# A change to a kernel

A Trainium2 kernel in raw Bass. Each change is traced through the code before it is run; then its result is given, and at the end why.

## The inputs

From the reference program:

~~~python
kernel_name = 'mk_recurrent_d2_jaxref_r8_86a2d3'
~~~

The reference program's inputs, by name, type and shape:

~~~text
L0_attn_x: float32 [8, 512, 128]
L0_attn_ln_w: float32 [4, 128]
L0_attn_ln_b: float32 [4, 128]
L0_attn_log_dt: float32 [4, 128]
L0_attn_A_re_log: float32 [4, 128, 32]
L0_attn_A_im: float32 [4, 128, 32]
L0_attn_C_re: float32 [4, 128, 32]
L0_attn_C_im: float32 [4, 128, 32]
L0_attn_D_skip: float32 [4, 128]
L0_attn_W_out: float32 [4, 256, 128]
L0_attn_b_out: float32 [4, 256]
L0_ffn_weight_fp8: float32 [128, 128]
L0_ffn_bias: float32 [128]
L0_ffn_input_scale: float32 [1]
L0_ffn_weight_scale: float32 [1]
L1_attn_time_decay: float32 [128, 1]
L1_attn_time_first: float32 [128, 1]
L1_attn_time_mix: float32 [1, 1, 128]
L1_attn_Wk: float32 [128, 128]
L1_attn_Wv: float32 [128, 128]
L1_attn_Wr: float32 [128, 128]
L1_attn_Wo: float32 [128, 128]
L1_ffn_gate_w: float32 [8, 128]
L1_ffn_shared_gate: float32 [256, 128]
L1_ffn_shared_up: float32 [256, 128]
L1_ffn_shared_down: float32 [128, 256]
L1_ffn_r_gate: float32 [8, 256, 128]
L1_ffn_r_up: float32 [8, 256, 128]
L1_ffn_r_down: float32 [8, 128, 256]
~~~

## The kernel

This version passes the check below. Parts that the changes do not touch are left out, as marked.

~~~python
from contextlib import ExitStack
import numpy as np
import concourse.bass as bass
from concourse import mybir
P = 128
ARENA = 30656
B, T, H = 8, 512, 128
C = T // P
NL, NM = 4, 32
NSMALL, NBIG = 32, 16
NPOW = NSMALL + NBIG
QH = 16
NQ = H // QH
NK = 3
E, F = 8, 256
NT = 40
REGION = B * T + P
XROW = H + 1
FMAX8 = 448.0
EPS = 1e-5
TWO_PI = 6.283185
LN2_HI = 0.693145751953125
LN2_LO = float(np.log(2) - 0.693145751953125)
ROUND = 12582912.0
CW = 4 * NK * P + T + P
ALU = mybir.AluOpType
ACT = mybir.ActivationFunctionType
AX = mybir.AxisListType.X
F32, BF16, I32, U32 = mybir.dt.float32, mybir.dt.bfloat16, mybir.dt.int32, mybir.dt.uint32
def ds(i, n=1):
    return bass.ds(i, n)
def build(nc, d):
    with ExitStack() as ctx:
        def sb(name, shape, dt=F32):
            return ctx.enter_context(nc.sbuf_tensor(name, shape, dt))
        def pb(name, shape):
            return ctx.enter_context(nc.psum_tensor(name, shape, F32))
        def sem(name):
            return ctx.enter_context(nc.semaphore(name))
        const = sb("const", [P, CW])
        ident = sb("ident", [P, P])
        spectra = sb("spectra", [P, NL, C, NK, H])
        ln_bias_response = sb("ln_bias_response", [P, NL, T])
# ... lines 44 to 63 left out
            def __init__(self, at):
                self.at = at
            def __call__(self, *shape):
                n = int(np.prod(shape))
                v = arena[:, self.at:self.at + n]
                self.at += n
                assert self.at <= ARENA
                if len(shape) == 1:
                    return v
                names = [chr(97 + i) for i in range(len(shape))]
                return v.rearrange(f"p ({' '.join(names)}) -> p {' '.join(names)}",
                                   **dict(zip(names, shape)))
# ... lines 76 to 97 left out
        NBIAS = NL * 2 * H + H
# ... lines 99 to 112 left out
        prod = cut(2, C, H)
# ... lines 114 to 121 left out
        tmps, at = [None], 0
        for dist in range(1, C):
# ... lines 124 to 193 left out
        zbank = pb("zbank", [P, NK, T])
        glbank = pb("glbank", [P, 2, T])
        ybank = [pb("ybank0", [P, T]), pb("ybank1", [P, T])]
        xbank = pb("xbank", [P, T])
        x_sorted = nc.dram_tensor("x_sorted", [E * REGION + P, XROW], F32).ap()
        y_routed = nc.dram_tensor("y_routed", [B * T + NT * P, H], F32).ap()
# ... lines 200 to 225 left out
        resp_ready = sem("resp_ready")
# ... lines 227 to 232 left out
        q8T_ready = sem("q8T_ready")
        ffn_psum = sem("ffn_psum")
        ffn_tanh = sem("ffn_tanh")
        g0_ready = sem("g0_ready")
        lstats = sem("lstats")
        lrstd = sem("lrstd")
        zn_ready = sem("zn_ready")
        z_ready = sem("z_ready")
        conv_step = sem("conv_step")
        y_psum = sem("y_psum")
        y_ready = sem("y_ready")
        glu_psum = sem("glu_psum")
        glu_tanh = sem("glu_tanh")
        glu_ready = sem("glu_ready")
        h_ready = sem("h_ready")
        zero_ready = sem("zero_ready")
        blanks_out = sem("blanks_out")
        routed_in = sem("routed_in")
        x_again_in = sem("x_again_in")
# ... lines 252 to 254 left out
        nstats = sem("nstats")
        nrstd = sem("nrstd")
# ... lines 257 to 298 left out
        routed_back = [sem(f"routed_back_{b}") for b in range(B)]
        tot_ready = sem("tot_ready")
        tot_silu = sem("tot_silu")
        gated = sem("gated")
        final_step = sem("final_step")
        dcols = sem("dcols")
        RSTD = 11
        WKV = 7
        PLACE = 12
        CONV = 7
        block = ctx.enter_context(nc.Block())
        PIECES = [(l, k) for l in range(1, NL) for k in range(NK + 1)]
        NPIECED = len(PIECES) // 2
        assert NPIECED == B - 2
        def pieces_at(n):
            return PIECES[2 * n:2 * n + 1], PIECES[2 * n + 1:2 * n + 2]
        def before_vbd(eng, q):
            eng.wait_ge(v_ready, 2 * (q + 1))
            if q >= 2:
                eng.wait_ge(taps_psum, q - 1)
        par = {}
        def k_par(k):
            return par["u"]
        def run_steps(eng, step, rstd0=None):
            if rstd0:
                for n in range(2):
                    rstd0(n)
            for k in range(4):
                par["u"] = k % 2
                step(k, k < 2, False)
            with eng.Fori(2, NL * B // 2 - 1) as i:
                for u in range(2):
                    par["u"] = u
                    step(2 * i + u, False, False)
            for k in range(NL * B - 2, NL * B + 2):
                par["u"] = k % 2
                step(k, False, True)
        def run_batches(eng, batch):
            batch(0, 0)
            batch(1, 1)
            with eng.Fori(1, B // 2 - 1) as i:
                for u in range(2):
                    batch(2 * i + u, u)
            batch(B - 2, 0)
            batch(B - 1, 1)
        def follows(n, ahead):
            return not isinstance(n, int) or n + ahead < B
        def run_tiles(eng, step):
            def at(k, u, rounds):
                step(k, u, lambda back: rounds * 2 + (u - back) // 4)
            for k in range(8):
                at(k, k, 0)
            with eng.Fori(1, NT // 8) as i:
                for u in range(8):
                    at(8 * i + u, u, i)
            for k in range(NT, NT + 4):
                at(k, k - NT, NT // 8)
        def live(k, back):
            return not isinstance(k, int) or 0 <= k - back < NT
        def at_least(n, v):
            return not isinstance(n, int) or n >= v
        @block.sync
        def _(sp):
# ... lines 362 to 365 left out
            sp.dma_start(const[:, :], d["const"]).then_inc(const_in, 16)
            sp.dma_start(ident[:, :], d["ident"]).then_inc(const_in, 16)
            sp.dma_start(ln_w_rows[:, :, :], d["ln_w"].partition_broadcast(P)).then_inc(rows_in, 16)
            sp.dma_start(d_row, d["d_skip"]).then_inc(rows_in, 16)
# ... lines 370 to 385 left out
            for e in range(0, E, 2):
                row = sp.value_load(blank_row[0:1, e:e + 1], min_val=0, max_val=E * REGION - P)
                sp.dma_start(x_sorted[ds(row, P), :], blank[:, :]).then_inc(blanks_out, 16)
            sp.wait_ge(blanks_out, 16 * (E + 1))
            for u in range(2):
                sp.wait_ge(scattered[u], 16 * C * B // 2)
            for k in range(NT):
                row = sp.value_load(tile_row[0:1, k:k + 1], min_val=0, max_val=E * REGION)
                if k >= 4:
                    sp.wait_ge(tile_turned, k - 3)
                    sp.wait_ge(ids_ready, 2 * (k - 3))
                sp.dma_start(xtok[:, k % 4, :], x_sorted[ds(row, P), :]).then_inc(tiles_in[k % 4], 16)
            for u in range(4):
                sp.wait_ge(stored[u], 16 * NT // 4)
# ... lines 400 to 407 left out
        def _(pool):
# ... lines 409 to 439 left out
            def turns_of(q):
                u = q % 2
                if q >= 2:
                    pool.wait_ge(part_ready, 2 * (q - 1))
                for j, (lo, n) in enumerate(((0, NSMALL), (NSMALL, NBIG))):
                    rate = small[:, 3 + j, QH * q:QH * (q + 1)]
                    pool.tensor_tensor(turns[:, u, :, lo:lo + n],
                                       rate.unsqueeze(2).broadcast_to([P, QH, n]),
                                       iota[:, lo:lo + n].unsqueeze(1).broadcast_to([P, QH, n]),
                                       ALU.mult).then_inc(turns_ready, 1)
# ... lines 450 to 452 left out
            for q in range(NQ):
# ... lines 454 to 457 left out
                pool.tensor_tensor(vbd_im[:, q % 2, :, :, :], v_im[:, q % 2, :, :].unsqueeze(2).broadcast_to(shape),
                                   cols[:, 11:11 + NL].unsqueeze(1).unsqueeze(3).broadcast_to(shape),
                                   ALU.mult).then_inc(vbd_im_ready, 1)
            def rstd(stat, done, n, u):
                even, odd = stats[:, u, :, 1], stats[:, u, :, 4]
                even2, odd2 = stats[:, u, :, 2], stats[:, u, :, 5]
                r = [rs[:, u, m, :] for m in range(8)]
                w = RSTD * n
                pool.wait_ge(stat, C * (n + 1))
                pool.tensor_tensor(r[2], even, odd, ALU.add).then_inc(done, 1)
                pool.tensor_tensor(r[3], even, odd, ALU.subtract).then_inc(done, 1)
                pool.tensor_tensor(r[4], even2, odd2, ALU.add).then_inc(done, 1)
                pool.wait_ge(done, w + 3)
                pool.tensor_tensor(r[5], r[3], r[3], ALU.mult).then_inc(done, 1)
                pool.wait_ge(done, w + 4)
                pool.tensor_tensor(r[6], r[5], pconst[:, 1, :], ALU.mult).then_inc(done, 1)
                pool.wait_ge(done, w + 5)
                pool.tensor_tensor(r[7], r[6], r[4], ALU.add).then_inc(done, 1)
                pool.wait_ge(done, w + 6)
                pool.tensor_tensor(r[3], r[7], pconst[:, 2, :], ALU.add).then_inc(done, 1)
                pool.wait_ge(done, w + 7)
                pool.tensor_tensor(r[4], r[3], pconst[:, 0, :], ALU.pow).then_inc(done, 1)
                pool.wait_ge(done, w + 8)
                pool.tensor_tensor(r[5], r[4], r[2], ALU.mult).then_inc(done, 1)
                pool.tensor_tensor(r[0], r[4], pconst[:, 3, :], ALU.mult).then_inc(done, 1)
                pool.wait_ge(done, w + 9)
                pool.tensor_tensor(r[1], r[5], pconst[:, 4, :], ALU.mult).then_inc(done, 1)
            with pool.Fori(0, B // 2) as i:
                for u in range(2):
                    rstd(xstats, xrstd, 2 * i + u, u)
            def first_residual(n):
                pool.wait_ge(h_ready, B + (NL - 1) * B + n + 1)
                if at_least(n, 1):
                    pool.wait_ge(x1_step, 2 * n)
                else:
                    pool.wait_ge(x_again_in, 16)
                hb, gb, xb = (t[:, n, :, :] if isinstance(n, int) else t[:, ds(n), :, :].squeeze(1) for t in (h, g0, x1))
                sgc = sg.rearrange("p (c h) -> p c h", c=C)
                pool.tensor_tensor(sgc, hb, gb, ALU.mult).then_inc(x1_step, 1)
                pool.wait_ge(x1_step, 2 * n + 1)
                pool.tensor_tensor(xb, xb, sgc, ALU.add).then_inc(x1_step, 1)
            def step(k, first, last):
                if not last:
                    rstd(lstats, lrstd, k + 2, k_par(k))
                if not first:
                    n = k - 2
                    pool.wait_ge(glu_ready, n + 1)
                    hb = h[:, ds(n % B), :, :].squeeze(1) if not isinstance(n, int) else h[:, n % B, :, :]
                    pool.tensor_tensor(hb, hb, prod[:, k_par(k), :, :], ALU.add).then_inc(h_ready, 1)
                if last and k < NL * B:
                    first_residual(k - (NL * B - 2))
                if last and 0 <= k - (NL * B - 1) < 2:
                    rstd(nstats, nrstd, k - (NL * B - 1), (k - (NL * B - 1)) % 2)
            run_steps(pool, step, rstd0=lambda n: rstd(lstats, lrstd, n, n % 2))
            def scaled(n, u):
                pool.wait_ge(mx_tanh, n + 1)
                pool.tensor_tensor(sc[:, u, 1, :], sc[:, u, 0, :], pconst[:, 5, :], ALU.mult).then_inc(sc_ready, 1)
                pool.wait_ge(sc_ready, 2 * n + 1)
                pool.tensor_tensor(sc[:, u, 1, :], sc[:, u, 1, :], pconst[:, 5, :], ALU.add).then_inc(sc_ready, 1)
                pool.wait_ge(sc_ready, 2 * n + 2)
                if at_least(n, 2):
                    pool.wait_ge(scattered[u], 16 * C * (n // 2))
                    pool.wait_ge(xs_ready, 2 * (n - 1))
                pool.tensor_tensor(xs[:, u, :, 0:H], xn1[:, u, :, :],
                                   sc[:, u, 1, :].unsqueeze(2).broadcast_to([P, C, H]), ALU.mult).then_inc(xs_ready, 1)
                pool.tensor_tensor(xs[:, u, :, H], id_f[:, ds(n * C, C)], pconst[:, 6, :], ALU.mult).then_inc(xs_ready, 1)
            def scatter(n, u):
                pool.wait_ge(place_step, PLACE * (n + 1))
                pool.wait_ge(xs_ready, 2 * (n + 1))
                for c in range(C):
                    pool.indirect_dma_start(x_sorted, bass.IndirectOffsetOnAxis(ap=slot[:, u, c:c + 1], axis=0),
                                            xs[:, u, c, :], None).then_inc(scattered[u], 16)
            first_residual(2)
            scaled(0, 0)
            for n in range(B):
                u = n % 2
                if n + 2 < B:
                    rstd(nstats, nrstd, n + 2, u)
                scatter(n, u)
                if n + 1 < B:
                    scaled(n + 1, 1 - u)
                pool.wait_ge(wkv_step, WKV * (n + 1))
# ... lines 540 to 551 left out
        def _(act):
# ... lines 553 to 564 left out
            def evacuate_taps(q):
                u = q % 2
                bank = (zbank if u == 0 else glbank)[0:NSMALL, 0:2, :]\
                    .rearrange("p a (h l d j) -> p (l d) (a h) j", l=NL, d=C, j=C, h=QH // 2)
                act.wait_ge(taps_psum, q + 1)
                for j in range(C):
                    out = taps[NSMALL * j:NSMALL * (j + 1), :, :, QH * q:QH * (q + 1)]\
                        .rearrange("p l d h -> p (l d) h")
                    nc.scalar.copy(out, bank[:, :, :, j]).then_inc(taps_ready, 1)
            def real_blocks(q):
                before_vbd(act, q)
                for l in range(NL):
                    rows = slice(NM * l, NM * (l + 1))
                    nc.scalar.copy(vbd_re[rows, q % 2, :, l, :], v_re[rows, q % 2, :, :]).then_inc(vbd_re_ready, 1)
            act.wait_ge(rows_in, 48)
            for q in range(NQ):
# ... lines 581 to 594 left out
            def take_piece(l, k):
                if k < NK:
                    act.wait_ge(spec_psum, NK * l + k + 1)
                    nc.scalar.copy(spectra[:, l, :, k, :], zbank[:, k, :].rearrange("p (d h) -> p d h", d=C))\
                        .then_inc(spec_ready, 1)
                else:
                    act.wait_ge(resp_psum, l + 1)
                    act.activation(ln_bias_response[:, l, :], ybank[1][:, :], ACT.Identity,
                                   scale=cols[:, l:l + 1]).then_inc(resp_ready, 1)
            def normalize(out, src, u, done):
                for c in range(C):
                    act.activation(out[:, c, :], src[:, c, :], ACT.Identity, scale=rs[:, u, 0, c:c + 1],
                                   bias=rs[:, u, 1, c:c + 1]).then_inc(done[c == C - 1], 1)
            def x_norm_of(n, u):
                act.wait_ge(xrstd, RSTD * (n + 1))
                normalize(h[:, ds(n), :, :].squeeze(1), x_in[:, ds(n), :, :].squeeze(1), u, (x_norm, h_ready))
            def make_zn(n, u):
                act.wait_ge(lrstd, RSTD * (n + 1))
                if not isinstance(n, int) or n >= 2:
                    act.wait_ge(z_ready, n - 1)
                hb = h[:, ds(n % B), :, :].squeeze(1) if not isinstance(n, int) else h[:, n % B, :, :]
                normalize(zn[:, u, :, :], hb, u, (zn_ready, zn_ready))
            def x_part(n, u, more, pieces=((), ())):
                if more:
                    x_norm_of(n + 1, 1 - u)
                else:
                    make_zn(0, 0)
                act.wait_ge(q8_turned, n + 1)
                nc.scalar.copy(q8T[:, u, :], ybank[0][:, :]).then_inc(q8T_ready, 1)
                for piece in pieces[0]:
                    take_piece(*piece)
                act.wait_ge(ffn_psum, n + 1)
                act.activation(th8[:, u, :, :], xbank[:, :].rearrange("p (c h) -> p c h", c=C),
                               ACT.Tanh).then_inc(ffn_tanh, 1)
                for piece in pieces[1]:
                    take_piece(*piece)
            act.wait_ge(kgen_idle, 1)
            x_norm_of(0, 0)
            for k in range(NK + 1):
                take_piece(0, k)
            for n in range(NPIECED):
                x_part(n, n % 2, True, pieces_at(n))
            x_part(B - 2, 0, True)
            x_part(B - 1, 1, False)
            def step(k, first, last):
                u = k_par(k)
                if not last or k + 1 < NL * B:
                    make_zn(k + 1, 1 - u)
                if not (isinstance(k, int) and (k < 1 or k > NL * B)):
                    n = k - 1
                    act.wait_ge(y_psum, n + 1)
                    if not (isinstance(n, int) and n < 2):
                        act.wait_ge(glu_psum, n - 1)
                    act.activation(y[:, 1 - u, :], ybank[1 - u][:, :], ACT.Gelu_apprx_tanh).then_inc(y_ready, 1)
                if not first:
                    n = k - 2
                    act.wait_ge(glu_psum, n + 1)
                    if not (isinstance(n, int) and n < 2):
                        act.wait_ge(glu_ready, n - 1)
                    act.activation(th[:, u, :, :],
                                   glbank[:, :, :].rearrange("p a (c o) -> p (a c) o", c=2)[:, :, H:2 * H],
                                   ACT.Tanh, scale=0.5).then_inc(glu_tanh, 1)
            run_steps(act, step)
            def norm1(n, u):
                act.wait_ge(nrstd, RSTD * (n + 1))
                if at_least(n, 2):
                    act.wait_ge(xs_ready, 2 * (n - 1))
                normalize(xn1[:, u, :, :], x1[:, ds(n), :, :].squeeze(1), u, (xn1_ready, xn1_ready))
            def take_turned(n, u):
                act.wait_ge(xn1_turned, n + 1)
                nc.scalar.copy(xT[:, u, :], ybank[0][:, :]).then_inc(xT_ready, 1)
            def best_tanh(n, u):
                act.wait_ge(place_step, PLACE * n + 2)
                act.activation(sc[:, u, 0, :], mx[:, u, :], ACT.Tanh, scale=0.5).then_inc(mx_tanh, 1)
            def take_outputs(n):
                act.wait_ge(down_psum, n + 1)
                nc.scalar.copy(fo[:, ds(n), :, :].squeeze(1), xbank[:, :].rearrange("p (c h) -> p c h", c=C))\
                    .then_inc(fo_ready, 1)
                act.wait_ge(attn_psum, n + 1)
                nc.scalar.copy(sa[:, ds(n), :, :].squeeze(1), ybank[1][:, :].rearrange("p (c h) -> p c h", c=C))\
                    .then_inc(sa_ready, 1)
# ... lines 676 to 680 left out
            def second(n, u):
# ... lines 682 to 685 left out
                if at_least(n, 1):
                    act.wait_ge(rw_ready, n)
                act.activation(tr, zbank[:, 2, :], ACT.Tanh, scale=0.5).then_inc(tr_ready, 1)
                def gate_tanh(f):
                    act.wait_ge(gu_psum, 2 * n + f + 1)
                    if f or at_least(n, 1):
                        act.wait_ge(ffn_step, 2 * (2 * n + f))
                    act.activation(tg, glbank[:, 0, :], ACT.Tanh, scale=0.5).then_inc(tg_ready, 1)
# ... lines 694 to 706 left out
            for e in range(1, E, 2):
                row = act.value_load(blank_row[0:1, e:e + 1], min_val=0, max_val=E * REGION - P)
                act.dma_start(x_sorted[ds(row, P), :], blank[:, :]).then_inc(blanks_out, 16)
            def step(k, u, quarter):
                if live(k, 1):
                    n = k - 1
                    act.wait_ge(gur_psum, n + 1)
                    if at_least(n, 2):
                        act.wait_ge(hr_ready, n - 1)
                    act.activation(sil[:, (u - 1) % 2, :], glbank[:, (u - 1) % 2, 0:F], ACT.Silu).then_inc(sil_ready, 1)
                if live(k, 4):
                    n = k - 4
                    act.wait_ge(y_r_psum, n + 1)
                    if at_least(n, 4):
                        act.wait_ge(stored[u % 4], 16 * quarter(4))
                    nc.scalar.copy(ytok[:, u % 4, :], (xbank[:, 0:P] if u % 2 else zbank[:, 2, 0:P])).then_inc(ytok_ready, 1)
            run_tiles(act, step)
            for b in range(B):
# ... lines 725 to 727 left out
        def _(pe):
# ... lines 729 to 744 left out
            def piece_of(l, k):
                pe.wait_ge(tapsw_ready, l + 1)
                if k < NK:
                    if l >= 1:
                        pe.wait_ge(spec_ready, NK * (l - 1) + k + 1)
                    pe.matmul(zbank[:, k, :], ker[:, k, :], taps_w[:, l, :, :], start=True, stop=False)
                    pe.matmul(zbank[:, k, H:T], ker2[:, k, :], taps_w[:, l, 0:C - 1, :],
                              start=False, stop=True).then_inc(spec_psum, 1)
                else:
                    if l >= 1:
                        pe.wait_ge(resp_ready, l)
                    for c in range(C):
                        mm = pe.matmul(ybank[1][:, c * P:T], taps[:, l, c, :], tri[:, 0:T - c * P],
                                       start=(c == 0), stop=(c == C - 1))
                    mm.then_inc(resp_psum, 1)
# ... lines 760 to 763 left out
            def x_part(n, u, past, pieces=((), ())):
                pe.wait_ge(q8_ready, 6 * (n + 1))
                if past:
                    pe.wait_ge(q8T_ready, n)
                for c in range(C):
                    mm = pe.transpose(ybank[0][:, c * P:(c + 1) * P], q8r[:, u, c * P:(c + 1) * P], ident[:, :])
                mm.then_inc(q8_turned, 1)
                for piece in pieces[0]:
                    piece_of(*piece)
                pe.wait_ge(q8T_ready, n + 1)
                if past:
                    pe.wait_ge(g0_ready, n)
                pe.matmul(xbank[:, :], ones3[:, :], b_ffn.unsqueeze(1).broadcast_to([3, C, H]), start=True, stop=False)
                for c in range(C):
                    mm = pe.matmul(xbank[:, c * H:(c + 1) * H], q8T[:, u, c * P:(c + 1) * P], w8[:, :],
                                   start=False, stop=(c == C - 1))
                mm.then_inc(ffn_psum, 1)
                for piece in pieces[1]:
                    piece_of(*piece)
            for n in range(B):
                x_part(n, n % 2, n > 0, pieces_at(n))
            def step(k, first, last):
                u = k_par(k)
                if not (isinstance(k, int) and k >= NL * B):
                    pe.wait_ge(zn_ready, C * (k + 1))
                    if not (isinstance(k, int) and k < 1):
                        pe.wait_ge(conv_step, CONV * k - 3)
                    for m in range(NK):
                        mm = pe.matmul(zbank[:, m, :], fwd[m], zn[:, u, :, :], start=True, stop=True)
                    mm.then_inc(z_ready, 1)
                if not (isinstance(k, int) and (k < 1 or k > NL * B)):
                    n = k - 1
                    pe.wait_ge(conv_step, CONV * (n + 1))
                    if not (isinstance(n, int) and n < 2):
                        pe.wait_ge(y_ready, n - 1)
                    resp = ln_bias_response[:, ds(n // B), :].squeeze(1) if not isinstance(n, int) \
                        else ln_bias_response[:, n // B, :]
                    pe.matmul(ybank[1 - u][:, :], ident[:, :], resp, start=True, stop=False)
                    for c in range(C):
                        for m in range(NK):
                            mm = pe.matmul(ybank[1 - u][:, c * P:(c + 1) * P], acc[:, 1 - u, m, c * H:(c + 1) * H],
                                           inv[:, m, :], start=False, stop=(c == C - 1 and m == NK - 1))
                    mm.then_inc(y_psum, 1)
                if not first:
                    n = k - 2
                    pe.wait_ge(y_ready, n + 1)
                    if not (isinstance(n, int) and n < 1):
                        pe.wait_ge(glu_ready, n)
                    dyn = not isinstance(n, int)
                    wg = w_glu[:, ds(n // B), :].squeeze(1) if dyn else w_glu[:, n // B, :]
                    bg = b_glu[:, ds(n // B), :].broadcast_to([3, 2, 2 * H]) if dyn \
                        else b_glu[:, n // B:n // B + 1, :].broadcast_to([3, 2, 2 * H])
                    for a in range(2):
                        pe.matmul(glbank[:, a, :], ones3[:, :], bg, start=True, stop=False)
                        for c in range(2):
                            mm = pe.matmul(glbank[:, a, c * 2 * H:(c + 1) * 2 * H],
                                           y[:, u, (2 * a + c) * P:(2 * a + c + 1) * P], wg,
                                           start=False, stop=(c == 1))
                    mm.then_inc(glu_psum, 1)
            run_steps(pe, step)
            def turn(n, u):
                pe.wait_ge(xn1_ready, C * (n + 1))
                if at_least(n, 1):
                    pe.wait_ge(place_step, PLACE * n - 4)
                for c in range(C):
                    mm = pe.transpose(ybank[0][:, c * P:(c + 1) * P], xn1[:, u, c, :], ident[:, :])
                mm.then_inc(xn1_turned, 1)
            def logits(n, u):
                pe.wait_ge(xT_ready, n + 1)
                for c in range(C):
                    mm = pe.matmul(ybank[0][:, c * E:(c + 1) * E], xT[:, u, c * P:(c + 1) * P], w_gate[:, :],
                                   start=True, stop=True)
                mm.then_inc(logit_psum, 1)
            def kvr(n):
                pe.wait_ge(xm_step, 2 * (n + 1))
                if at_least(n, 1):
                    pe.wait_ge(wkv_step, WKV * (n - 1) + 1)
                    pe.wait_ge(tr_ready, n)
                for m in range(3):
                    mm = pe.matmul(zbank[:, m, :], w_attn[:, m, :], xm, start=True, stop=True)
                mm.then_inc(kvr_psum, 1)
# ... lines 845 to 860 left out
            def ranks(n):
                pe.wait_ge(place_step, PLACE * n + 6)
                rank = ybank[0][:, C * E:2 * C * E]
                pe.matmul(rank, strict16[:, :], oh16[:, :], start=True, stop=False)
                for c in range(1, C):
                    pe.matmul(rank[:, c * E:], ones16[:, :], oh16[:, 0:(C - c) * E], start=False, stop=False)
                pe.matmul(rank, ones16[:, :], cum16[:, :].unsqueeze(1).broadcast_to([P, C, E]),
                          start=False, stop=True).then_inc(rank_psum, 1)
            turn(0, 0)
            pe.wait_ge(w_half, 2)
# ... lines 871 to 876 left out
                def gate_up(f):
                    if f or at_least(n, 1):
                        pe.wait_ge(ffn_step, 2 * (2 * n + f))
                    for m in range(2):
                        mm = pe.matmul(glbank[:, m, :], w_sgu[:, m, f * P:(f + 1) * P], xT[:, u, :],
                                       start=True, stop=True)
                    mm.then_inc(gu_psum, 1)
# ... lines 884 to 904 left out
            def step(k, u, quarter):
                def expert(back):
                    if u - back not in loaded:
                        loaded[u - back] = pe.value_load(tile_e[0:1, ds(k - back)], min_val=0, max_val=E - 1)
                    return loaded[u - back]
                if u == 0:
                    loaded.clear()
                e_up = expert(1) if live(k, 1) else None
                e_down = expert(4) if live(k, 4) else None
                if live(k, 0):
                    pe.wait_ge(tiles_in[u % 4], 16 * (quarter(0) + 1))
                    if at_least(k, 2):
                        pe.wait_ge(tile_copied, k - 1)
                    pe.transpose(zbank[:, u % 2, 0:P], xtok[:, u % 4, 0:H], ident[:, :]).then_inc(tile_turned, 1)
                if live(k, 4):
                    n, e = k - 4, e_down
                    pe.wait_ge(hT_ready, n + 1)
                    if at_least(n, 2):
                        pe.wait_ge(ytok_ready, n - 1)
                    out = xbank[:, 0:P] if u % 2 else zbank[:, 2, 0:P]
                    for f in range(2):
                        mm = pe.matmul(out, hT_r[:, u % 2, f * P:(f + 1) * P],
                                       routed[:, ds(e * (2 * H) + E * 2 * F + f * H, H)], start=(f == 0), stop=(f == 1))
                    mm.then_inc(y_r_psum, 1)
                if live(k, 3):
                    n, v = k - 3, (u - 3) % 2
                    pe.wait_ge(hr_ready, n + 1)
                    if at_least(n, 2):
                        pe.wait_ge(hT_ready, n - 1)
                    for f in range(2):
                        mm = pe.transpose(ybank[v][:, f * P:(f + 1) * P], h_r[:, v, f * P:(f + 1) * P], ident[:, :])
                    mm.then_inc(hr_turned, 1)
                if live(k, 1):
                    n, v, e = k - 1, (u - 1) % 2, e_up
                    pe.wait_ge(tile_copied, n + 1)
                    if at_least(n, 2):
                        pe.wait_ge(hr_ready, n - 1)
                    pe.matmul(glbank[:, v, :], xt_r[:, v, :], routed[:, ds(e * (2 * F), 2 * F)],
                              start=True, stop=True).then_inc(gur_psum, 1)
            run_tiles(pe, step)
        @block.vector
        def _(dve):
            links = [0]
            def link(ins):
                links[0] += 1
                ins.then_inc(dve_chain, 1)
                dve.wait_ge(dve_chain, links[0])
            def tt(o, a, b, op):
                link(dve.tensor_tensor(o, a, b, op))
            def ts(o, a, s1, s2, op0, op1=None):
                link(dve.tensor_scalar(o, a, s1, s2, op0) if op1 is None
                     else dve.tensor_scalar(o, a, s1, s2, op0, op1))
            def stt(o, a, s, b, op0, op1):
                link(dve.scalar_tensor_tensor(out=o, in0=a, scalar=s, in1=b, op0=op0, op1=op1))
            S = [small[:, i, :] for i in range(22)]
            dt, alpha, ea, em1, s1, s2 = S[5], S[6], S[7], S[8], S[9], S[10]
            beta, c_re, c_im = raw[:, 2, :], raw[:, 3, :], raw[:, 4, :]
            def exact_exp(x, lo, n):
                k, rem, p, s = [small[:, lo + n * m:lo + n * (m + 1), :] for m in range(4)]
                ts(rem, x, -87.0, 88.0, ALU.max, ALU.min)
                ts(k, rem, float(np.log2(np.e)), ROUND, ALU.mult, ALU.add)
                ts(k, k, -ROUND, None, ALU.add)
                stt(rem, k, -LN2_HI, rem, ALU.mult, ALU.add)
                stt(rem, k, -LN2_LO, rem, ALU.mult, ALU.add)
                ts(s.bitcast(I32), k, 127.0, 2.0 ** 23, ALU.add, ALU.mult)
                ts(p, rem, 1.0 / 5040, None, ALU.mult)
                for c in (1.0 / 720, 1.0 / 120, 1.0 / 24, 1.0 / 6, 0.5, 1.0):
                    stt(p, p, c, rem, ALU.add, ALU.mult)
                return p, s
# ... lines 974 to 1021 left out
            def reduce_turns(q):
                u = q % 2
                dve.wait_ge(turns_ready, 2 * (q + 1))
                if q >= 2:
                    dve.wait_ge(sines_ready, 2 * (q - 1))
                ts(apart[:, u, :, :], turns[:, u, :, :], ROUND, -ROUND, ALU.add, ALU.add)
                dve.tensor_tensor(part[:, u, :, :], turns[:, u, :, :], apart[:, u, :, :], ALU.subtract).then_inc(part_ready, 1)
                dve.wait_ge(part_ready, 2 * q + 1)
                dve.tensor_scalar(apart[:, u, :, :].bitcast(I32), part[:, u, :, :].bitcast(I32), 0x7FFFFFFF, None,
                                  ALU.bitwise_and).then_inc(part_ready, 1)
# ... lines 1032 to 1044 left out
                def coef(x):
                    return x[:, QH * q:QH * (q + 1)].unsqueeze(2).broadcast_to([P, QH, NBIG])
# ... lines 1047 to 1083 left out
            def norm_stats(src, u, done):
                for c in range(C):
                    dve.bn_stats(stats[:, u, c, :], src[:, c, :]).then_inc(done, 1)
            def quantize(n, u, past):
# ... lines 1088 to 1090 left out
                dve.wait_ge(x_norm, (C - 1) * (n + 1))
                dve.wait_ge(h_ready, n + 1)
                xn = h[:, ds(n), :, :].squeeze(1).rearrange("p c h -> p (c h)")
                dve.tensor_scalar(q8, xn, idle[:, 2:3], FMAX8, ALU.mult, ALU.min).then_inc(q8_ready, 1)
# ... lines 1095 to 1103 left out
                dve.wait_ge(q8_ready, w + 5)
                dve.tensor_tensor(q8r[:, u, :], q8, q8s, ALU.subtract).then_inc(q8_ready, 1)
            def gate0(n, u):
                dve.wait_ge(ffn_tanh, n + 1)
                dve.scalar_tensor_tensor(out=g0[:, ds(n), :, :].squeeze(1), in0=th8[:, u, :, :], scalar=1.0,
                                         in1=xbank[:, :].rearrange("p (c h) -> p c h", c=C),
                                         op0=ALU.add, op1=ALU.mult).then_inc(g0_ready, 1)
            def layer_stats(n, u):
                if not isinstance(n, int) or n >= 2:
                    dve.wait_ge(zn_ready, C * (n - 1))
                dve.wait_ge(h_ready, n + 1)
                hb = h[:, ds(n % B), :, :].squeeze(1) if not isinstance(n, int) else h[:, n % B, :, :]
                norm_stats(hb, u, lstats)
            def x_part(n, u, more, past):
                quantize(n, u, past)
                if more:
                    norm_stats(x_in[:, ds(n + 2), :, :].squeeze(1), u, xstats)
                else:
                    layer_stats(n - (B - 2), u)
                if past:
                    gate0(n - 1, 1 - u)
            dve.wait_ge(x_in_s, 16)
            for u in range(2):
                norm_stats(x_in[:, u, :, :], u, xstats)
            x_part(0, 0, True, False)
            x_part(1, 1, True, True)
            with dve.Fori(1, B // 2 - 1) as i:
                for u in range(2):
                    x_part(2 * i + u, u, True, True)
            x_part(B - 2, 0, False, True)
            x_part(B - 1, 1, False, True)
            gate0(B - 1, 1)
            def step(k, first, last):
                u = k_par(k)
                dyn = not isinstance(k, int)
                if dyn or k < NL * B:
                    w = CONV * k
                    dve.wait_ge(z_ready, k + 1)
                    if dyn or k >= 2:
                        dve.wait_ge(y_psum, k - 1)
                    if dyn or k >= 1:
                        dve.wait_ge(conv_step, w)
                    for dist in range(C):
                        n = C - dist
                        sp_d = spectra[:, ds(k // B), dist, :, :].squeeze(1) if dyn else spectra[:, k // B, dist, :, :]
                        dst = acc[:, u, :, :] if dist == 0 else tmps[dist]
                        dve.tensor_tensor(dst.rearrange("p k (c h) -> p k c h", c=n),
                                          zbank[:, :, 0:n * H].rearrange("p k (c h) -> p k c h", c=n),
                                          sp_d.unsqueeze(2).broadcast_to([P, NK, n, H]),
                                          ALU.mult).then_inc(conv_step, 1)
                    for dist in range(1, C):
                        dve.wait_ge(conv_step, w + C + dist - 1)
                        a = acc[:, u, :, dist * H:]
                        dve.tensor_tensor(a, a, tmps[dist], ALU.add).then_inc(conv_step, 1)
                if not first:
                    n = k - 2
                    dve.wait_ge(glu_tanh, n + 1)
                    if not (isinstance(n, int) and n < 2):
                        dve.wait_ge(h_ready, B + n - 1)
                    dve.scalar_tensor_tensor(
                        out=prod[:, u, :, :], in0=th[:, u, :, :], scalar=1.0,
                        in1=glbank[:, :, :].rearrange("p a (c o) -> p (a c) o", c=2)[:, :, 0:H],
                        op0=ALU.add, op1=ALU.mult).then_inc(glu_ready, 1)
                if not last:
                    layer_stats(k + 2, u)
                elif 0 <= k - (NL * B - 1) < 2:
                    n = k - (NL * B - 1)
                    dve.wait_ge(x1_step, 2 * (n + 1))
                    norm_stats(x1[:, n, :, :], n % 2, nstats)
            run_steps(dve, step)
            dve.tensor_scalar(w_attn[:, 3, :], w_attn[:, 3, :], 0.5, None, ALU.mult).then_inc(w_half, 1)
            dve.tensor_scalar(w_sd[:, :, :], w_sd[:, :, :], 0.5, None, ALU.mult).then_inc(w_half, 1)
            ts(dcol[:, 3:4], cols[:, 4:5], -1.0, 1.0, ALU.mult, ALU.add)
            dve.wait_ge(dcols, 3)
            link(dve.memset(s_num[:, 0:1], 0.0))
            link(dve.memset(s_den[:, 0:1], 0.0))
            def mix(n, u):
                dve.wait_ge(xT_ready, n + 1)
                dve.tensor_scalar(xm, xT[:, u, :], cols[:, 4:5], None, ALU.mult).then_inc(xm_step, 1)
                dve.wait_ge(xm_step, 2 * n + 1)
                dve.scalar_tensor_tensor(out=xm[:, 1:T], in0=xT[:, u, 0:T - 1], scalar=dcol[:, 3:4],
                                         in1=xm[:, 1:T], op0=ALU.mult, op1=ALU.add).then_inc(xm_step, 1)
# ... lines 1186 to 1242 left out
            def second(n, u):
                routing = place_tokens(n + 1, 1 - u) if follows(n, 1) else iter(())
                dve.wait_ge(kvr_psum, n + 1)
                if at_least(n, 1):
                    dve.wait_ge(ek_ready, n)
                dve.tensor_scalar(kmin, zbank[:, 0, :], 60.0, None, ALU.min).then_inc(kmin_ready, 1)
                if follows(n, 1):
                    mix(n + 1, 1 - u)
# ... lines 1251 to 1258 left out
                dve.wait_ge(ek_ready, n + 1)
                dve.tensor_tensor(kv, ek, zbank[:, 1, :], ALU.mult).then_inc(wkv_step, 1)
                next(routing, None)
                step_decay = dcol[:, 1:2].broadcast_to([P, T])
# ... lines 1263 to 1267 left out
                def shared(f):
                    dve.wait_ge(tg_ready, 2 * n + f + 1)
                    dve.scalar_tensor_tensor(out=sl, in0=tg, scalar=1.0, in1=glbank[:, 0, :], op0=ALU.add,
                                             op1=ALU.mult).then_inc(ffn_step, 1)
                    next(routing, None)
                    dve.wait_ge(ffn_step, 2 * (2 * n + f) + 1)
                    dve.tensor_tensor(hs[:, u, f, :], sl, glbank[:, 1, :], ALU.mult).then_inc(ffn_step, 1)
# ... lines 1275 to 1320 left out
            def step(k, u, quarter):
                if live(k, 0):
                    dve.wait_ge(tile_turned, k + 1)
                    if at_least(k, 2):
                        dve.wait_ge(gur_psum, k - 1)
                    dve.tensor_copy(xt_r[:, u % 2, :], zbank[:, u % 2, 0:P]).then_inc(tile_copied, 1)
                    if at_least(k, 8):
                        dve.wait_ge(stored[u % 4], 16 * quarter(4))
                    row = xtok[:, u % 4, H:XROW]
                    dve.scalar_tensor_tensor(out=shift[:, u:u + 1], in0=row, scalar=float(B * T), in1=own_rows[:, ds(k)],
                                             op0=ALU.is_ge, op1=ALU.mult).then_inc(ids_ready, 1)
                    dve.wait_ge(ids_ready, 2 * k + 1)
                    dve.tensor_tensor(ids[:, u:u + 1], row, shift[:, u:u + 1], ALU.add).then_inc(ids_ready, 1)
                if live(k, 3):
                    n, v = k - 3, (u - 3) % 2
                    dve.wait_ge(hr_turned, n + 1)
                    if at_least(n, 2):
                        dve.wait_ge(y_r_psum, n - 1)
                    dve.tensor_copy(hT_r[:, v, :], ybank[v][:, 0:2 * P]).then_inc(hT_ready, 1)
                if live(k, 1):
                    n, v = k - 1, (u - 1) % 2
                    dve.wait_ge(sil_ready, n + 1)
                    if at_least(n, 2):
                        dve.wait_ge(hr_turned, n - 1)
                    dve.tensor_tensor(h_r[:, v, :], sil[:, v, :], glbank[:, v, F:2 * F],
                                      ALU.mult).then_inc(hr_ready, 1)
# ... lines 1347 to 1359 left out
    def comps(a, b, kinds):
        return [kinds[0](a, b), kinds[1](a, b), kinds[2](a, b)]
# ... lines 1362 to 1374 left out
    def modes(name):
        return x[name].transpose(0, 2, 1).reshape(NL * NM, H)
# ... lines 1377 to 1404 left out
def kernel(**inputs):
    import concourse.bacc as bacc
    from concourse.bass_utils import run_bass_kernel_spmd
    nc = bacc.Bacc("TRN2", target_bir_lowering=False, num_devices=1)
    arrays = laid_out({k: np.asarray(v) for k, v in inputs.items()})
    d = {k: nc.dram_tensor(f"in_{k}", a.shape, F32, kind="ExternalInput").ap() for k, a in arrays.items()}
    d["out"] = nc.dram_tensor("out", (P, B, C, H), F32, kind="ExternalOutput").ap()
    build(nc, d)
    r = run_bass_kernel_spmd(nc, [{f"in_{k}": a for k, a in arrays.items()}], core_ids=[0])
    return np.ascontiguousarray(r.results[0]["out"].transpose(1, 2, 0, 3)).reshape(B, T, H)
~~~

## The check

Each version is built for the chip and then run in the instruction-level simulator with its race detector on. The run must end, and the outputs must be finite and agree with the reference within bounds. A version can fail by a data race, a semaphore race, a deadlock, NaN or inf, wrong values, a read of memory that it has not written, or a refusal by the build. The simulator fills memory that was never written with NaN and refuses most reads of bytes that still belong to an earlier tile. The race detector takes semaphore waits and drains, with what follows from them, as order. Queue order serves between TensorE's matmuls and transposes, except in the row-tile case below; on another engine it does not order a compute instruction's write after an earlier compute instruction's read, whatever the distance. It also counts as data races, when nothing orders them, two engines on one PSUM bank and 32-partition quadrant, reads included; two matmuls from different row tiles of one tiling mode into one bank and quadrant; and two Pool instructions in which different Q7 cores both read or both write the same 16 partitions, the cores being counted from each operand's start partition. A wait on an engine's compute instruction covers its earlier compute instructions. Most reads of SBUF or PSUM bytes last written under another tensor's name are refused, padding included.

## Change 1, to the kernel above

~~~diff
--- before.py
+++ after.py
@@ -239,6 +239,8 @@
         zn_ready = sem("zn_ready")
         z_ready = sem("z_ready")
         conv_step = sem("conv_step")
+        far_step = sem("far_step")
+        resp_placed = sem("resp_placed")
         y_psum = sem("y_psum")
         y_ready = sem("y_ready")
         glu_psum = sem("glu_psum")
@@ -305,7 +307,7 @@
         RSTD = 11
         WKV = 7
         PLACE = 12
-        CONV = 7
+        CONV = 5
         block = ctx.enter_context(nc.Block())
         PIECES = [(l, k) for l in range(1, NL) for k in range(NK + 1)]
         NPIECED = len(PIECES) // 2
@@ -319,20 +321,23 @@
         par = {}
         def k_par(k):
             return par["u"]
-        def run_steps(eng, step, rstd0=None):
-            if rstd0:
-                for n in range(2):
-                    rstd0(n)
+        def run_steps(eng, step):
             for k in range(4):
                 par["u"] = k % 2
-                step(k, k < 2, False)
-            with eng.Fori(2, NL * B // 2 - 1) as i:
+                step(k)
+            with eng.Fori(2, NL * B // 2 - 2) as i:
                 for u in range(2):
                     par["u"] = u
-                    step(2 * i + u, False, False)
-            for k in range(NL * B - 2, NL * B + 2):
+                    step(2 * i + u)
+            for k in range(NL * B - 4, NL * B + 2):
                 par["u"] = k % 2
-                step(k, False, True)
+                step(k)
+        def behind(k, back):
+            return not isinstance(k, int) or 0 <= k - back < NL * B
+        def ahead(k, more):
+            return not isinstance(k, int) or k + more < NL * B
+        def of(n, t):
+            return t[:, n // B] if isinstance(n, int) else t[:, ds(n // B)].squeeze(1)
         def run_batches(eng, batch):
             batch(0, 0)
             batch(1, 1)
@@ -496,19 +501,36 @@
                 pool.tensor_tensor(sgc, hb, gb, ALU.mult).then_inc(x1_step, 1)
                 pool.wait_ge(x1_step, 2 * n + 1)
                 pool.tensor_tensor(xb, xb, sgc, ALU.add).then_inc(x1_step, 1)
-            def step(k, first, last):
-                if not last:
-                    rstd(lstats, lrstd, k + 2, k_par(k))
-                if not first:
+            def step(k):
+                u = k_par(k)
+                if ahead(k, 0):
+                    pool.wait_ge(z_ready, k + 1)
+                    if behind(k, 1):
+                        pool.wait_ge(far_step, 2 * k)
+                    shape = [P, NK, 1, H]
+                    pool.tensor_tensor(tmps[3].rearrange("p k (c h) -> p k c h", c=1),
+                                       zbank[:, :, 0:H].rearrange("p k (c h) -> p k c h", c=1),
+                                       of(k, spectra)[:, C - 1, :, :].unsqueeze(2), ALU.mult).then_inc(far_step, 1)
+                    pool.wait_ge(conv_step, CONV * k + 1)
+                    pool.wait_ge(far_step, 2 * k + 1)
+                    two = tmps[2][:, :, H:2 * H]
+                    pool.tensor_tensor(two, two, tmps[3], ALU.add).then_inc(far_step, 1)
+                if ahead(k, 2):
+                    pool.wait_ge(zn_ready, C * (k + 1))
+                    rstd(lstats, lrstd, k + 2, u)
+                if behind(k, 2):
                     n = k - 2
                     pool.wait_ge(glu_ready, n + 1)
                     hb = h[:, ds(n % B), :, :].squeeze(1) if not isinstance(n, int) else h[:, n % B, :, :]
-                    pool.tensor_tensor(hb, hb, prod[:, k_par(k), :, :], ALU.add).then_inc(h_ready, 1)
-                if last and k < NL * B:
+                    pool.tensor_tensor(hb, hb, prod[:, u, :, :], ALU.add).then_inc(h_ready, 1)
+                if not ahead(k, 2) and ahead(k, 0):
                     first_residual(k - (NL * B - 2))
-                if last and 0 <= k - (NL * B - 1) < 2:
-                    rstd(nstats, nrstd, k - (NL * B - 1), (k - (NL * B - 1)) % 2)
-            run_steps(pool, step, rstd0=lambda n: rstd(lstats, lrstd, n, n % 2))
+                if not ahead(k, 1) and k <= NL * B:
+                    rstd(nstats, nrstd, k - (NL * B - 1), 1 - u)
+            for n in range(2):
+                rstd(lstats, lrstd, n, n)
+            run_steps(pool, step)
+            first_residual(2)
             def scaled(n, u):
                 pool.wait_ge(mx_tanh, n + 1)
                 pool.tensor_tensor(sc[:, u, 1, :], sc[:, u, 0, :], pconst[:, 5, :], ALU.mult).then_inc(sc_ready, 1)
@@ -527,7 +549,6 @@
                 for c in range(C):
                     pool.indirect_dma_start(x_sorted, bass.IndirectOffsetOnAxis(ap=slot[:, u, c:c + 1], axis=0),
                                             xs[:, u, c, :], None).then_inc(scattered[u], 16)
-            first_residual(2)
             scaled(0, 0)
             for n in range(B):
                 u = n % 2
@@ -636,17 +657,26 @@
                 x_part(n, n % 2, True, pieces_at(n))
             x_part(B - 2, 0, True)
             x_part(B - 1, 1, False)
-            def step(k, first, last):
+            def place_resp(n, u):
+                nc.scalar.copy(ybank[u][:, :], of(n, ln_bias_response)).then_inc(resp_placed, 1)
+            act.wait_ge(resp_ready, NL)
+            act.wait_ge(q8T_ready, B)
+            for n in range(2):
+                place_resp(n, n)
+            def step(k):
                 u = k_par(k)
-                if not last or k + 1 < NL * B:
+                if ahead(k, 1):
                     make_zn(k + 1, 1 - u)
-                if not (isinstance(k, int) and (k < 1 or k > NL * B)):
+                if behind(k, 1):
                     n = k - 1
                     act.wait_ge(y_psum, n + 1)
                     if not (isinstance(n, int) and n < 2):
                         act.wait_ge(glu_psum, n - 1)
                     act.activation(y[:, 1 - u, :], ybank[1 - u][:, :], ACT.Gelu_apprx_tanh).then_inc(y_ready, 1)
-                if not first:
+                    if ahead(n, 2):
+                        act.wait_ge(y_ready, n + 1)
+                        place_resp(n + 2, 1 - u)
+                if behind(k, 2):
                     n = k - 2
                     act.wait_ge(glu_psum, n + 1)
                     if not (isinstance(n, int) and n < 2):
@@ -782,29 +812,26 @@
                     piece_of(*piece)
             for n in range(B):
                 x_part(n, n % 2, n > 0, pieces_at(n))
-            def step(k, first, last):
+            def step(k):
                 u = k_par(k)
-                if not (isinstance(k, int) and k >= NL * B):
+                if ahead(k, 0):
                     pe.wait_ge(zn_ready, C * (k + 1))
                     if not (isinstance(k, int) and k < 1):
-                        pe.wait_ge(conv_step, CONV * k - 3)
+                        pe.wait_ge(conv_step, CONV * k - 2)
+                        pe.wait_ge(far_step, 2 * k - 1)
                     for m in range(NK):
                         mm = pe.matmul(zbank[:, m, :], fwd[m], zn[:, u, :, :], start=True, stop=True)
                     mm.then_inc(z_ready, 1)
-                if not (isinstance(k, int) and (k < 1 or k > NL * B)):
+                if behind(k, 1):
                     n = k - 1
                     pe.wait_ge(conv_step, CONV * (n + 1))
-                    if not (isinstance(n, int) and n < 2):
-                        pe.wait_ge(y_ready, n - 1)
-                    resp = ln_bias_response[:, ds(n // B), :].squeeze(1) if not isinstance(n, int) \
-                        else ln_bias_response[:, n // B, :]
-                    pe.matmul(ybank[1 - u][:, :], ident[:, :], resp, start=True, stop=False)
+                    pe.wait_ge(resp_placed, n + 1)
                     for c in range(C):
                         for m in range(NK):
                             mm = pe.matmul(ybank[1 - u][:, c * P:(c + 1) * P], acc[:, 1 - u, m, c * H:(c + 1) * H],
                                            inv[:, m, :], start=False, stop=(c == C - 1 and m == NK - 1))
                     mm.then_inc(y_psum, 1)
-                if not first:
+                if behind(k, 2):
                     n = k - 2
                     pe.wait_ge(y_ready, n + 1)
                     if not (isinstance(n, int) and n < 1):
@@ -1110,7 +1137,7 @@
                                          op0=ALU.add, op1=ALU.mult).then_inc(g0_ready, 1)
             def layer_stats(n, u):
                 if not isinstance(n, int) or n >= 2:
-                    dve.wait_ge(zn_ready, C * (n - 1))
+                    dve.wait_ge(lrstd, RSTD * (n - 1))
                 dve.wait_ge(h_ready, n + 1)
                 hb = h[:, ds(n % B), :, :].squeeze(1) if not isinstance(n, int) else h[:, n % B, :, :]
                 norm_stats(hb, u, lstats)
@@ -1133,40 +1160,42 @@
             x_part(B - 2, 0, False, True)
             x_part(B - 1, 1, False, True)
             gate0(B - 1, 1)
-            def step(k, first, last):
+            layer_stats(2, 0)
+            def step(k):
                 u = k_par(k)
-                dyn = not isinstance(k, int)
-                if dyn or k < NL * B:
+                if ahead(k, 0):
                     w = CONV * k
                     dve.wait_ge(z_ready, k + 1)
-                    if dyn or k >= 2:
+                    if behind(k, 2):
                         dve.wait_ge(y_psum, k - 1)
-                    if dyn or k >= 1:
+                    if behind(k, 1):
                         dve.wait_ge(conv_step, w)
-                    for dist in range(C):
+                    for dist in range(C - 2, -1, -1):
                         n = C - dist
-                        sp_d = spectra[:, ds(k // B), dist, :, :].squeeze(1) if dyn else spectra[:, k // B, dist, :, :]
+                        sp_d = of(k, spectra)[:, dist, :, :]
                         dst = acc[:, u, :, :] if dist == 0 else tmps[dist]
                         dve.tensor_tensor(dst.rearrange("p k (c h) -> p k c h", c=n),
                                           zbank[:, :, 0:n * H].rearrange("p k (c h) -> p k c h", c=n),
                                           sp_d.unsqueeze(2).broadcast_to([P, NK, n, H]),
                                           ALU.mult).then_inc(conv_step, 1)
-                    for dist in range(1, C):
-                        dve.wait_ge(conv_step, w + C + dist - 1)
+                    for dist in range(1, C - 1):
+                        dve.wait_ge(conv_step, w + C - 2 + dist)
+                        if dist == C - 2:
+                            dve.wait_ge(far_step, 2 * (k + 1))
                         a = acc[:, u, :, dist * H:]
                         dve.tensor_tensor(a, a, tmps[dist], ALU.add).then_inc(conv_step, 1)
-                if not first:
+                if behind(k, 2):
                     n = k - 2
                     dve.wait_ge(glu_tanh, n + 1)
-                    if not (isinstance(n, int) and n < 2):
+                    if behind(n, 2):
                         dve.wait_ge(h_ready, B + n - 1)
                     dve.scalar_tensor_tensor(
                         out=prod[:, u, :, :], in0=th[:, u, :, :], scalar=1.0,
                         in1=glbank[:, :, :].rearrange("p a (c o) -> p (a c) o", c=2)[:, :, 0:H],
                         op0=ALU.add, op1=ALU.mult).then_inc(glu_ready, 1)
-                if not last:
-                    layer_stats(k + 2, u)
-                elif 0 <= k - (NL * B - 1) < 2:
+                if ahead(k, 3):
+                    layer_stats(k + 3, 1 - u)
+                elif NL * B - 1 <= k <= NL * B:
                     n = k - (NL * B - 1)
                     dve.wait_ge(x1_step, 2 * (n + 1))
                     norm_stats(x1[:, n, :, :], n % 2, nstats)
~~~

### Trace

1. Hunks in order.
 - Two semaphores are added, `far_step` and `resp_placed`.
 - `CONV` goes from 7 to 5.
 - `run_steps` drops its flags. The loop now covers i = 2..13, and the peeled tail covers k = 28..33. The helpers `behind`, `ahead` and `of` are added.
 - The Pool `step` gains a multiply from `zbank` and `spectra` into `tmps[3]`, plus an add into `tmps[2]`. Its `rstd` moves behind `zn_ready`, and `first_residual(2)` moves earlier.
 - ScalarE gains `place_resp`, which writes `ybank[u]`.
 - PE drops the identity matmul of the response, changes its waits, and accumulates with `start=False` only.
 - DVE `layer_stats` waits on `lrstd` and runs one batch further ahead.
 - The DVE convolution does dist 2, 1, 0 and the adds for dist 1, 2.

2. Trip coverage. The head is k = 0..3. `Fori(2, NL * B // 2 - 2)` gives i = 2..13, so k = 4..27. The tail is `range(28, 34)`. Every k in 0..33 appears once, with `par["u"]` equal to k % 2. `behind(k, back)` is true for a dynamic k of 4 or more, where each back of 1 or 2 is valid. `ahead(k, 3)` at k = 27 means batch 30, below 32. Coverage agrees.

3. `conv_step` counts. The DVE step has multiplies for dist 2, 1, 0, which bring it to w+1, w+2 and w+3. The adds for dist 1 and 2 bring it to w+4 and w+5, so 5 per step matches `CONV`. The add for dist 1 waits w+C-2+1 = w+3, which is all multiplies. The add for dist 2 waits w+4 and `far_step` 2(k+1). At k = 0 those values are 3, 4 and 2; at k = 10 they are 53, 54 and 22; at k = 31 they are 158, 159 and 64. The counts close.

4. The split sum. `tmps[2]` holds two chunks, added to `acc` from 2H onwards, so its second chunk lands on chunk 3. `two = tmps[2][:, :, H:2 * H]` is that chunk, and `tmps[3]` is the dist 3 product for chunk 3. Pool waits `conv_step` CONV*k+1, the dist 2 multiply, before it reads and writes `two`. The arithmetic is right. For the next trip, DVE overwrites `tmps[2]` only after `dve.wait_ge(conv_step, w)`, that is, after the add that read it.

5. PE's reuse of `zbank`. At step k it waits `CONV * k - 2`, which is 5(k-1)+3, so every DVE multiply of k-1 is done. It also waits `far_step` 2k-1, the Pool multiply of k-1. Both readers are covered.

6. Is the new Pool operand legal? The added instruction is `pool.tensor_tensor(tmps[3]..., zbank[:, :, 0:H]..., of(k, spectra)[:, C - 1, :, :]..., ALU.mult)`. `zbank` comes from `zbank = pb("zbank", [P, NK, T])`, and `pb` calls `nc.psum_tensor`, so it is PSUM. The engine `pool` is the one that issues `pool.indirect_dma_start`, a GpSimd operation. The Trainium skill's PSUM page says GpSimd has no PSUM read or write port, and that any GpSimd op with a PSUM operand fails the compiler back end's verifier. Printed Pool instructions elsewhere use `stats`, `rs`, `pconst`, `h`, `prod`, `xs` and `turns`, with no PSUM tile among them. The instruction is emitted unconditionally, already at k = 0 because `ahead(0, 0)` holds. The finding is an operand that the engine cannot reach, met while the kernel is built.

7. If that were not refused, how would the banks be ordered? Pool and DVE both wait `z_ready` k+1 and then read the banks of `zbank` on all quadrants. DVE's first multiply has no wait on `far_step`, and Pool's multiply has none on `conv_step` k's values. Two engines on one bank and quadrant with no order would count as a race. This is met only after a successful build.

8. `place_resp` and the `has_written` bits. ScalarE writes `ybank[u]`, then PE accumulates with `start=False`. The Trainium skill's PSUM page says ScalarE writes do not change the bits, and that a matmul without `first_mm` overwrites where a bit is clear. For `ybank[1]`, the last response group began with the c = 0 matmul over columns 0:T, so all 512 columns have their bits set. For `ybank[0]`, the last writers are the four transposes in `x_part`, one per 128 columns. If each transpose clears the bank's bits, only columns 384..511 remain set, and the response of batch 0 would be overwritten in columns 0..383. The flag that `pe.transpose` sets is not printed. This is a possible wrong value, again later than the build.

9. Who orders the ScalarE write against earlier uses of the banks? Before the first two placements, ScalarE waits `resp_ready` NL and `q8T_ready` B. The latter covers the copies from `ybank[0]`, which themselves waited on the transposes. In the steps, `act.wait_ge(y_ready, n + 1)` follows the Gelu read of `ybank[1 - u]` and precedes `place_resp(n + 2, 1 - u)`. PE waits `resp_placed` n+1, and `y_psum` n+1 precedes the Gelu. The removed `y_ready` n-1 wait on PE is replaced by that chain. The order holds.

10. `layer_stats` and `rstd`. Batch n waits `lrstd` RSTD*(n-1), which is the end of `rstd` for n-2, the last reader of that stats slot. Stats of 2 come before the steps, and step k produces k+3. Pool's `rstd` for k+2 therefore takes its stats from DVE step k-1. It waits `zn_ready` C*(k+1) before overwriting the `rs[u]` used by batch k. ScalarE makes batch k+1 at step k from `rstd` done in Pool step k-1. No cycle appears. At k = 28, `ahead(28, 3)` gives batch 31, the last.

11. The tail. At k = 30 and 31 Pool runs `first_residual(0)` and `(1)`. DVE at k = 31 waits `x1_step` 2 and at k = 32 waits 4, and Pool's `rstd(nstats, ...)` at k = 31 and 32 uses `1 - u`, which is 0 and then 1. These match. `first_residual(2)` after the steps needs `h_ready` B+27, which was reached by then.

12. Weighing. The semaphore arithmetic of the new split is sound. The PSUM input of the Pool multiply is illegal on every schedule and is met at the build, ahead of the unordered Pool and DVE reads of step 7 and of the possible lost response of step 8. The forecast is that the build rejects the kernel because a GpSimd instruction reads `zbank` in PSUM.

Verdict before the run: the build refuses it (chance of passing: 2 in 100).

### Result

The version was refused by the build.

~~~text
ValueError: I-995 (InstTensorTensor): ins[0], tensor 'zbank', is in PSUM, which the Pool engine (nc.gpsimd) cannot read or write, and the compiler refuses it. Issue this instruction on nc.vector or nc.scalar, or give it a tensor in SBUF
  line 412, in build: @block.gpsimd
  line 532, in _: run_steps(pool, step)
  line 327, in run_steps: step(k)
  line 511, in step: pool.tensor_tensor(tmps[3].rearrange("p k (c h) -> p k c h", c=1),
~~~

## Trying a fix

Step 6 found it: ins[0] of I-995 is `zbank`, which the Pool multiply reads at line 511. The vector engine must form that product, leaving Pool the SBUF add. Step 8's possible loss is mended too: TensorE seeds batches 0 and 1, setting every written-bit before ScalarE places responses.

~~~diff
--- before.py
+++ after.py
@@ -505,11 +505,4 @@
                 u = k_par(k)
                 if ahead(k, 0):
-                    pool.wait_ge(z_ready, k + 1)
-                    if behind(k, 1):
-                        pool.wait_ge(far_step, 2 * k)
-                    shape = [P, NK, 1, H]
-                    pool.tensor_tensor(tmps[3].rearrange("p k (c h) -> p k c h", c=1),
-                                       zbank[:, :, 0:H].rearrange("p k (c h) -> p k c h", c=1),
-                                       of(k, spectra)[:, C - 1, :, :].unsqueeze(2), ALU.mult).then_inc(far_step, 1)
                     pool.wait_ge(conv_step, CONV * k + 1)
                     pool.wait_ge(far_step, 2 * k + 1)
@@ -662,6 +655,4 @@
             act.wait_ge(resp_ready, NL)
             act.wait_ge(q8T_ready, B)
-            for n in range(2):
-                place_resp(n, n)
             def step(k):
                 u = k_par(k)
@@ -813,4 +804,8 @@
             for n in range(B):
                 x_part(n, n % 2, n > 0, pieces_at(n))
+            pe.wait_ge(resp_ready, NL)
+            for n in range(2):
+                pe.matmul(ybank[n][:, :], ident[:, :], ln_bias_response[:, 0, :],
+                          start=True, stop=False).then_inc(resp_placed, 1)
             def step(k):
                 u = k_par(k)
@@ -1171,5 +1166,5 @@
                     if behind(k, 1):
                         dve.wait_ge(conv_step, w)
-                    for dist in range(C - 2, -1, -1):
+                    for dist in range(C - 1, -1, -1):
                         n = C - dist
                         sp_d = of(k, spectra)[:, dist, :, :]
@@ -1178,5 +1173,5 @@
                                           zbank[:, :, 0:n * H].rearrange("p k (c h) -> p k c h", c=n),
                                           sp_d.unsqueeze(2).broadcast_to([P, NK, n, H]),
-                                          ALU.mult).then_inc(conv_step, 1)
+                                          ALU.mult).then_inc(far_step if dist == C - 1 else conv_step, 1)
                     for dist in range(1, C - 1):
                         dve.wait_ge(conv_step, w + C - 2 + dist)
~~~

Pool now touches only SBUF. The vector product raises `far_step` to 2k+1, Pool's add to 2k+2, and the vector add of distance 2 waits for the latter, so `CONV` stays 5. `resp_placed` reaches 2 on TensorE before ScalarE's first increment, which follows `y_psum` 1. The risk is a fault in the rest of the change that the refusal hid, such as a dynamic index in `of` or an unordered pair; a pass is more likely. Chance of passing: 77 in 100.

The patched version stopped with an error in the simulator.

~~~text
RuntimeError: I-3371: start=False matmul into ybank0 outside an open accumulation group in that PSUM bank (none started, already stopped, or the data belongs to another group): missing start=True?
~~~

### A second try, on top of the first

The first fault is gone: the build accepts the kernel and the simulator now runs it. I-3371 is another fault of change 1, which the refusal hid, and the seeding patch covered only part of it. The seed opens a group in `ybank0` for batch 0, and the matmul with c = C-1 and m = NK-1 stops it. Batch 2 uses `ybank0` again, holding only what `place_resp(2, 0)` wrote on ScalarE, and its first matmul has `start=False`: no group is open. Batch 3 would meet the same in `ybank[1]`. Each batch needs a TensorE start that carries its response. The identity matmul supplies it, with `y_ready` n-1 guarding the bank, so `place_resp`, its semaphore and the seeds go; the convolution split stays.

~~~diff
--- before.py
+++ after.py
@@ -241,5 +241,4 @@
         conv_step = sem("conv_step")
         far_step = sem("far_step")
-        resp_placed = sem("resp_placed")
         y_psum = sem("y_psum")
         y_ready = sem("y_ready")
@@ -651,8 +650,4 @@
             x_part(B - 2, 0, True)
             x_part(B - 1, 1, False)
-            def place_resp(n, u):
-                nc.scalar.copy(ybank[u][:, :], of(n, ln_bias_response)).then_inc(resp_placed, 1)
-            act.wait_ge(resp_ready, NL)
-            act.wait_ge(q8T_ready, B)
             def step(k):
                 u = k_par(k)
@@ -665,7 +660,4 @@
                         act.wait_ge(glu_psum, n - 1)
                     act.activation(y[:, 1 - u, :], ybank[1 - u][:, :], ACT.Gelu_apprx_tanh).then_inc(y_ready, 1)
-                    if ahead(n, 2):
-                        act.wait_ge(y_ready, n + 1)
-                        place_resp(n + 2, 1 - u)
                 if behind(k, 2):
                     n = k - 2
@@ -804,8 +796,4 @@
             for n in range(B):
                 x_part(n, n % 2, n > 0, pieces_at(n))
-            pe.wait_ge(resp_ready, NL)
-            for n in range(2):
-                pe.matmul(ybank[n][:, :], ident[:, :], ln_bias_response[:, 0, :],
-                          start=True, stop=False).then_inc(resp_placed, 1)
             def step(k):
                 u = k_par(k)
@@ -821,5 +809,7 @@
                     n = k - 1
                     pe.wait_ge(conv_step, CONV * (n + 1))
-                    pe.wait_ge(resp_placed, n + 1)
+                    if behind(n, 2):
+                        pe.wait_ge(y_ready, n - 1)
+                    pe.matmul(ybank[1 - u][:, :], ident[:, :], of(n, ln_bias_response), start=True, stop=False)
                     for c in range(C):
                         for m in range(NK):
~~~

Every batch now opens its own group with `start=True`, as in the passing kernel, so I-3371 cannot recur in `ybank0` or `ybank1`. The wait on `y_ready` n-1 follows the Gelu read of batch n-2 in the same bank, and `zn_ready` orders the response rows. Not yet run to the end are, among others, the Pool add with its `far_step` counts and the earlier `layer_stats`; both were recounted and close, so a pass is likely. Chance of passing: 86 in 100.

The patched version passed the check.

The pass confirms both repairs together, in the simulator and not on a chip: Pool adds only SBUF operands, and each response group opens on TensorE. The patch cures both faults for the check. It gives up ScalarE's placement of the responses and returns the distance-3 product to the vector engine; Pool's add and the earlier `layer_stats` stay. PE's wait on `far_step` is now redundant behind `conv_step`. "Each batch needs a TensorE start that carries its response" is too strong: adding the response after evacuation is another way. So is "The vector engine must form that product": the build's message also allows giving Pool a tensor in SBUF.

## Why change 1 failed

The Trainium skill's PSUM page decides the refusal: GpSimd has no PSUM port. Before the change, the vector engine, which may read PSUM, did all four products in `for dist in range(C)`, and Pool added only SBUF tensors.

The second fault has its own rule. As this kernel writes its matmuls, the simulator takes a `start=False` one only inside an open accumulation group of that bank. A ScalarE write opens none, and a stopped group stays stopped. Before the change, the `ident` matmul with `start=True` opened each batch's group and put the response into it.

The PSUM page's rule goes by the written-bits instead: such a matmul adds where the bit is set and overwrites where it is clear. A value other than 0 placed by ScalarE is therefore kept only where the bit is set; a seed through TensorE, or an add after evacuation, does not depend on that. By the written-bits alone, the two seeds of the first try would have let the responses placed later be added to; I-3371 stopped that version by the simulator's group rule.

On a chip. The build refuses this version, so no program exists and nothing reaches a chip.

The trace in hindsight. Step 6 decided the refusal, naming the instruction, the operand and the build as the place. The counts of steps 2, 3, 5, 10 and 11 hold for the version as changed.

Step 7's unordered Pool and DVE reads of `zbank` were not run, and are absent from the patched version, where Pool does not read it.

Step 8 looked at the right lines but asked only about the written-bits, and so found a doubt for `ybank[0]` alone. It did not ask whether a group was open. In change 1 as written, the last group in `ybank[1]` before the steps was stopped by its c = C-1 matmul, the flags of the transposes that last wrote `ybank[0]` are not printed, and each batch in the steps began with `start=False`. Step 9's order holds, but order opens no group.

Whether batch 0's response would have been lost stayed unsettled: the flag of `pe.transpose` is not printed, and the first try put its own start ahead of that batch.

To carry over. When a change moves an instruction to Pool, trace every operand to its allocation before checking any wait: one PSUM tensor among them is refused at the build, however well it is ordered. When it takes `start=True` from a bank's first matmul, ask what opens the group for each reuse of that bank, besides what the written-bits hold.
